# Start-up reordering of a raw-semaphore GRU + FFN kernel: load order and load semaphores, first gate matmuls, PE warm-up, and the schedule of early input products and weight splitting

A Trainium2 kernel in raw Bass, reviewed for correctness before it was run.

## The reference

~~~python
import numpy as np
import jax
import jax.numpy as jnp
def _softmax(x, axis=-1):
    return jax.nn.softmax(x, axis=axis)
def _gelu(x):
    return jax.nn.gelu(x, approximate=True)
def _silu(x):
    return jax.nn.silu(x)
def _sigmoid(x):
    return jax.nn.sigmoid(x)
def _layernorm(x, axis=-1, eps=1e-05):
    m = jnp.mean(x, axis=axis, keepdims=True)
    v = jnp.var(x, axis=axis, keepdims=True)
    return (x - m) / jnp.sqrt(v + eps)
def _scatter_add(tgt, idx, src, axis=0):
    return tgt.at[idx].add(src)
def _segment_sum(src, seg, n):
    return jax.ops.segment_sum(src, seg, n)
kernel_name = 'mk_adaln_ffn_d1_seqx_r8_ed85ca'
def setup_inputs(seed: int=0):
    np.random.seed(seed)
    _w = jnp.asarray
    def _rec_inputs():
        import jax
        import jax.numpy as jnp
        _rk = jax.random.key(seed)
        x = -1.394e-06 + 0.9999 * jax.random.normal(jax.random.fold_in(_rk, 1), (32, 32, 256), jnp.float32)
        _lenS = 32 - jax.random.randint(jax.random.fold_in(_rk, 7), (32,), 0, max(1, 32 // 4) + 1, jnp.int32)
        _lenS2 = 32 - jax.random.randint(jax.random.fold_in(_rk, 8), (32,), 0, max(1, 32 // 4) + 1, jnp.int32)
        cond_2048 = -0.00499425 + 1.0058 * jax.random.normal(jax.random.fold_in(_rk, 11), (32, 256), jnp.float32)
        return (x, cond_2048)
    x, cond_2048 = _rec_inputs()
    def _L0_cond_setup():
        import jax, jax.numpy as jnp
        import numpy as np
        B, T, D = (16, 128, 256)
        key = jax.random.key(seed)
        k0, k1, k2, k3 = jax.random.split(key, 4)
        scale = 1.0 / np.sqrt(D)
        return {'initial_state': jax.random.normal(k0, (B, D), jnp.float32), 'inputs': jax.random.normal(k1, (B, T, D), jnp.float32), 'W_ih': jax.random.normal(k2, (D, 3 * D), jnp.float32) * scale, 'W_hh': jax.random.normal(k3, (D, 3 * D), jnp.float32) * scale, 'b_ih': jnp.zeros((3 * D,), jnp.float32), 'b_hh': jnp.zeros((3 * D,), jnp.float32)}
    _L0_cond_all = _L0_cond_setup()
    _L0_cond_in = {k: v for k, v in _L0_cond_all.items() if k in ('W_ih', 'W_hh', 'b_ih', 'b_hh')}
    del _L0_cond_all
    def _L0_ffn_setup():
        import jax, jax.numpy as jnp
        import numpy as np
        H = 256
        I = 128
        K = 8
        E = 128
        TOPK = 4
        EPS = 1e-08
        key = jax.random.key(seed)
        ks = jax.random.split(key, 10)
        s = 0.02
        return {'x': jax.random.normal(ks[0], (4, 256, H), jnp.float32), 'w_router': jax.random.normal(ks[1], (H, E), jnp.float32) * s, 'w_gate': jax.random.normal(ks[2], (H, K * I), jnp.float32) * s, 'w_up': jax.random.normal(ks[3], (H, K * I), jnp.float32) * s, 'w_down': jax.random.normal(ks[4], (I, H), jnp.float32) * s, 'amplitudes': jax.random.normal(ks[5], (E, K, 2), jnp.float32) * 0.1, 'expert_scale': jnp.ones((E,), jnp.float32), 'shared_w_gate': jax.random.normal(ks[6], (H, 2 * I), jnp.float32) * s, 'shared_w_up': jax.random.normal(ks[7], (H, 2 * I), jnp.float32) * s, 'shared_w_down': jax.random.normal(ks[8], (2 * I, H), jnp.float32) * s}
    _L0_ffn_all = _L0_ffn_setup()
    _L0_ffn_in = {k: v for k, v in _L0_ffn_all.items() if k in ('w_router', 'w_gate', 'w_up', 'w_down', 'amplitudes', 'expert_scale', 'shared_w_gate', 'shared_w_up', 'shared_w_down')}
    del _L0_ffn_all
    return {'x': x, 'cond_2048': cond_2048, 'L0_cond_W_ih': _L0_cond_in['W_ih'], 'L0_cond_W_hh': _L0_cond_in['W_hh'], 'L0_cond_b_ih': _L0_cond_in['b_ih'], 'L0_cond_b_hh': _L0_cond_in['b_hh'], 'L0_ffn_w_router': _L0_ffn_in['w_router'], 'L0_ffn_w_gate': _L0_ffn_in['w_gate'], 'L0_ffn_w_up': _L0_ffn_in['w_up'], 'L0_ffn_w_down': _L0_ffn_in['w_down'], 'L0_ffn_amplitudes': _L0_ffn_in['amplitudes'], 'L0_ffn_expert_scale': _L0_ffn_in['expert_scale'], 'L0_ffn_shared_w_gate': _L0_ffn_in['shared_w_gate'], 'L0_ffn_shared_w_up': _L0_ffn_in['shared_w_up'], 'L0_ffn_shared_w_down': _L0_ffn_in['shared_w_down']}
def reference(x, cond_2048, L0_cond_W_ih, L0_cond_W_hh, L0_cond_b_ih, L0_cond_b_hh, L0_ffn_w_router, L0_ffn_w_gate, L0_ffn_w_up, L0_ffn_w_down, L0_ffn_amplitudes, L0_ffn_expert_scale, L0_ffn_shared_w_gate, L0_ffn_shared_w_up, L0_ffn_shared_w_down):
    import jax
    import jax.numpy as jnp
    def _L0_cond_ref(initial_state, inputs, W_ih, W_hh, b_ih, b_hh):
        import jax, jax.numpy as jnp
        import numpy as np
        B, T, D = (16, 128, 256)
        def cell(h, x):
            gi = x @ W_ih + b_ih
            gh = h @ W_hh + b_hh
            i_r, i_z, i_n = jnp.split(gi, 3, axis=-1)
            h_r, h_z, h_n = jnp.split(gh, 3, axis=-1)
            r = jax.nn.sigmoid(i_r + h_r)
            z = jax.nn.sigmoid(i_z + h_z)
            n = jnp.tanh(i_n + r * h_n)
            h_new = (1.0 - z) * n + z * h
            return (h_new, h_new)
        xs = jnp.swapaxes(inputs, 0, 1)
        _, hs = jax.lax.scan(cell, initial_state, xs)
        return jnp.swapaxes(hs, 0, 1)
    def _L0_ffn_ref(x, w_router, w_gate, w_up, w_down, amplitudes, expert_scale, shared_w_gate, shared_w_up, shared_w_down):
        import jax, jax.numpy as jnp
        import numpy as np
        H = 256
        I = 128
        K = 8
        E = 128
        TOPK = 4
        EPS = 1e-08
        B, S, _ = x.shape
        T = B * S
        xt = x.reshape(T, H)
        probs = jax.nn.softmax(xt @ w_router, axis=-1)
        topk_p, topk_idx = jax.lax.top_k(probs, TOPK)
        topk_w = topk_p / (jnp.sum(topk_p, axis=-1, keepdims=True) + EPS)
        gate = (xt @ w_gate).reshape(T, K, I)
        up = (xt @ w_up).reshape(T, K, I)
        basis = jax.nn.silu(gate) * up
        p = amplitudes[..., 0] ** 2 + amplitudes[..., 1] ** 2
        mix = p / (jnp.sum(p, axis=-1, keepdims=True) + EPS)
        mix_sel = mix[topk_idx]
        mixed = jnp.einsum('tek,tki->tei', mix_sel, basis)
        down = jnp.einsum('tei,ih->teh', mixed, w_down)
        coeff = topk_w * expert_scale[topk_idx]
        out = jnp.einsum('teh,te->th', down, coeff)
        shared = jax.nn.silu(xt @ shared_w_gate) * (xt @ shared_w_up) @ shared_w_down
        out = out + shared
        return out.reshape(B, S, H)
    x = x + _L0_ffn_ref(_L0_cond_ref(cond_2048, x, L0_cond_W_ih, L0_cond_W_hh, L0_cond_b_ih, L0_cond_b_hh), L0_ffn_w_router, L0_ffn_w_gate, L0_ffn_w_up, L0_ffn_w_down, L0_ffn_amplitudes, L0_ffn_expert_scale, L0_ffn_shared_w_gate, L0_ffn_shared_w_up, L0_ffn_shared_w_down)
    return x
_drawn_inputs = setup_inputs
def setup_inputs(seed=0):
    import zlib
    import numpy as np
    out = dict(_drawn_inputs(seed))
    spreads = {'L0_cond_b_ih': (0.0, 0.8), 'L0_cond_b_hh': (0.0, 0.8), 'L0_ffn_expert_scale': (1.0, 0.6)}
    factors = {'cond_2048': 8.0,
     'L0_cond_W_ih': 8.0,
     'L0_cond_W_hh': 8.0,
     'L0_ffn_w_router': 8.0,
     'L0_ffn_w_gate': 8.0,
     'L0_ffn_w_up': 8.0,
     'L0_ffn_w_down': 8.0,
     'L0_ffn_amplitudes': 8.0,
     'L0_ffn_shared_w_gate': 8.0,
     'L0_ffn_shared_w_up': 8.0,
     'L0_ffn_shared_w_down': 8.0}
    for name, (base, spread) in spreads.items():
        noise = np.random.default_rng([zlib.crc32(name.encode()), seed]).standard_normal(out[name].shape)
        drawn = base * np.exp(spread * noise) if base else spread * noise
        out[name] = jnp.asarray(drawn.astype(out[name].dtype))
    for name, factor in factors.items():
        out[name] = (out[name] * factor).astype(out[name].dtype)
    return out
~~~

## The kernel before

This version passed the check below.

Parts that the change does not touch are left out, as marked.

~~~python
from contextlib import ExitStack
import concourse.bass as bass
from concourse import mybir
F32 = mybir.dt.float32
F32R = mybir.dt.float32r
BF16 = mybir.dt.bfloat16
ALU = mybir.AluOpType
ACT = mybir.ActivationFunctionType
B, T, D = 32, 32, 256
P = 128
Q = 32
NJ = P // Q
FJ = D // NJ
KB = D // P
TC = P // B
NC = T // TC
E, K, I = 128, 8, 128
TOPK, EPS = 4, 1e-8
UW = 256
NU = K * I // UW + 1
NB = 3
LOWEST, HIGHEST = -3.0e38, 3.0e38
HN, R, Z, IN = 0, FJ, 2 * FJ, 3 * FJ
WARM = 16
SKEW = 2
EARLY = [4, 5, 6, 7, 10, 11, 14, 15, 18, 19, 22, 23, 26, 27, 30, 31]
EARLY_PAIRS = [[1], [2], [3], [4, 5], [6], [7]]
TURN_PAIR = {0: 2, 2: 4, 3: 6}
KEEP_PAIR_SCALAR = {0: 2}
KEEP_PAIR_VECTOR = {2: 4, 3: 6}
HI_AT = [(0, 0), (0, 0), (0, 2), (2, 4), (4, 6), (6, 8), (8, 10)]
LO_VECTOR_AT = [[], [], [], [], [3], [], [7], [9]]
LO_POOL_AT = [[], [], [0], [1], [2], [4], [5, 6], [8]]
NE = len(EARLY)
def build(nc, x, cond, w_ih, w_hh, b_ih, b_hh, w_router, w_gate, w_up, w_down, amplitudes, expert_scale,
          sw_gate, sw_up, sw_down, out):
    with ExitStack() as ctx:
        def sb(name, shape, dt=F32):
            return ctx.enter_context(nc.sbuf_tensor(name, shape, dt))
        def bank(name):
            return ctx.enter_context(nc.psum_tensor(name, [P, 512], F32))
        def sem(name):
            return ctx.enter_context(nc.semaphore(name))
        whh = sb("whh", [P, KB, 3 * D])
        wih = sb("wih", [P, KB, 3 * D])
        wraw = sb("wraw", [P, KB, 2, UW * NU])
        whi = sb("whi", [P, KB, 2, UW * NU], F32R)
        wlo = sb("wlo", [P, KB, 2, UW * NU], F32R)
        rraw = sb("rraw", [P, KB, E])
        wrouter = sb("wrouter", [P, KB, 2, E], F32R)
        draw = sb("draw", [P, 3, D])
# ... lines 52 to 57 left out
        early = sb("early", [P, NE, 4 * FJ])
        empty = sb("empty", [P, 2 * P], BF16)
        pick4 = sb("pick4", [NJ, NJ, Q])
        ident = sb("ident", [P, P])
# ... lines 62 to 68 left out
        xT = sb("xT", [P, NC, KB, TC * B])
        xtok = sb("xtok", [P, NC, D])
        h0 = sb("h0", [P, FJ])
        hT0 = sb("hT0", [P, FJ])
# ... lines 73 to 101 left out
        quarter = sb("quarter", [P, 2 * I])
        mixed = sb("mixed", [P, I])
        dhi = sb("dhi", [P, 2, 3, P], F32R)
        dlo = sb("dlo", [P, 2, 3, P], F32R)
        ot = sb("ot", [P, 2, D])
        gates = [bank("gates0"), bank("gates1")]
        unit_bank = [bank(f"unit{n}") for n in range(NB)]
        route = bank("route")
        turned = bank("turned")
        down = bank("down")
        LOGITS, EMT, COEF = slice(0, 2 * E), slice(2 * E, 3 * E), slice(3 * E, 3 * E + K)
        last_turned, last_down = gates[1], gates[0]
        early_bank = unit_bank + [turned, down]
        scaled_up = qc[:, 0:2 * UW].rearrange("p (n c) -> p n c", n=2)
        ld_bias = sem("ld_bias")
        ld_wih = sem("ld_wih")
        ld_whh = sem("ld_whh")
        ld_h0 = sem("ld_h0")
        ld_x = [sem(f"ld_x{pair}") for pair in range(NC // 2)]
        ld_mix = sem("ld_mix")
        ld_routed = [sem(f"ld_routed{pair}") for pair in range(2)]
        ld_shared = sem("ld_shared")
        ld_router = sem("ld_router")
        ld_down = sem("ld_down")
        zeroed = sem("zeroed")
        const_ready = sem("const_ready")
        omz_ready = sem("omz_ready")
        empty_ready = sem("empty_ready")
        lx_ready = sem("lx_ready")
        tail_mix = sem("tail_mix")
        bias_step = sem("bias_step")
        mix_step = sem("mix_step")
        x_raised = sem("x_raised")
        x_turned = sem("x_turned")
        x_pair_turned = sem("x_pair_turned")
        bias_raised = sem("bias_raised")
        bias_ready = sem("bias_ready")
        early_raised = sem("early_raised")
# ... lines 140 to 175 left out
        stored = [sem("stored0"), sem("stored1")]
        TOPK_STEPS = 7
        MIX_STEPS = 5
        PIECES = [(u, s) for u in range(NU) for s in range(KB)]
        LO_VECTOR = sum(LO_VECTOR_AT, [])
        LO_POOL = sum(LO_POOL_AT, [])
        LAST = NC - 1
        block = ctx.enter_context(nc.Block())
        def pairs(w):
            return w.rearrange("(p s) n -> p s n", s=KB)
        def natural(tile, columns):
            return tile[:, columns].rearrange("p (c s) -> p c s", s=KB)
        def by_block(tile, a):
            return tile[:, :, a].rearrange("p (s c) -> p c s", s=KB)
        def unit_order(p):
            return list(range(NU)) if p < NC - 1 else [NU - 1] + list(range(NU - 1))
        def load_x(queue, c0, c1):
            for c in range(c0, c1):
                queue.dma_start(xtok[:, c, :], x.rearrange("b (c t) d -> b c t d", t=TC)[:, c]).then_inc(ld_x[c // 2], 16)
        def x_block(t, s):
            return xT[:, t // TC, s, B * (t % TC):B * (t % TC + 1)]
        @block.sync
        def _(sp):
            load_x(sp, 0, 1)
            for s in range(KB):
                sp.dma_start(wih[:, s, :], pairs(w_ih)[:, s, :]).then_inc(ld_wih, 16)
            sp.dma_start(whh[:, :, 0:D], pairs(w_hh)[:, :, 2 * D:3 * D]).then_inc(ld_whh, 16)
            sp.dma_start(whh[:, :, D:3 * D], pairs(w_hh)[:, :, 0:2 * D]).then_inc(ld_whh, 16)
            load_x(sp, 2, NC)
            sp.dma_start(rraw[:, :, :], pairs(w_router)).then_inc(ld_router, 16)
            for pair in range(2):
                cols = slice(2 * UW * pair, 2 * UW * (pair + 1))
                for a, w in enumerate((w_gate, w_up)):
                    sp.dma_start(wraw[:, :, a, cols], pairs(w)[:, :, cols])\
                        .then_inc(ld_routed[pair], 16)
            for a, w in enumerate((sw_gate, sw_up)):
                sp.dma_start(wraw[:, :, a, K * I:K * I + 2 * I], pairs(w))\
                    .then_inc(ld_shared, 16)
            sp.dma_start(amp[:, :, :], amplitudes).then_inc(ld_mix, 16)
            sp.dma_start(scale_e[:, :], expert_scale.rearrange("(e o) -> e o", o=1)).then_inc(ld_mix, 16)
            sp.dma_start(draw[:, 0, :], w_down).then_inc(ld_down, 16)
            sp.dma_start(draw[:, 1:3, :], sw_down.rearrange("(s p) n -> p s n", p=P)).then_inc(ld_down, 16)
            def store(p):
                sp.wait_ge(out_ready, p + 1)
                sp.dma_start(out.rearrange("b (c t) d -> c b t d", t=TC)[p], ot[:, p % 2, :])\
                    .then_inc(stored[p % 2], 16)
            for p in range(NC):
                store(p)
            for parity in range(2):
                sp.wait_ge(stored[parity], 16 * (NC // 2))
        @block.gpsimd
        def _(pool):
# ... lines 228 to 265 left out
            def lo_piece(i):
# ... lines 267 to 269 left out
                for a in range(2):
                    last = pool.tensor_tensor(wlo[:, s, a, cols], wraw[:, s, a, cols], whi[:, s, a, cols].bitcast(F32),
                                              ALU.subtract)
                last.then_inc(w_lo_pool, 1)
            def lo_down():
                pool.wait_ge(w_hi, len(PIECES) + 2)
                for a in range(3):
                    last = pool.tensor_tensor(dlo_w[:, a, :], draw[:, a, :], dhi_w[:, a, :].bitcast(F32), ALU.subtract)
                last.then_inc(w_lo_pool, 1)
            def mixing(f):
                p, k = f // TC, f % TC
# ... lines 281 to 285 left out
            for c in range(NC):
                for k in range(TC):
                    t = TC * c + k
                    halves(t)
                    if t < len(LO_POOL_AT):
                        for i in LO_POOL_AT[t]:
                            lo_piece(i)
                    if t == TC + SKEW + 4:
                        lo_down()
                    mixing(t - TC - SKEW)
            for f in range(T - TC - SKEW, TC * LAST):
                mixing(f)
            scale_basis(LAST - 1, 1)
            add_basis(LAST - 1)
            scaled = q[:, LAST % 2, :]
            pool.wait_ge(q_ready, NU * LAST + 3)
            pool.tensor_tensor(half[:, 0:2 * I], scaled[:, 0:2 * I], scaled[:, 2 * I:4 * I], ALU.add)\
                .then_inc(tail_mix, 1)
            pool.wait_ge(tail_mix, 1)
            pool.wait_ge(q_ready, NU * LAST + 4)
            pool.tensor_tensor(quarter[:, :], half[:, 0:2 * I], scaled[:, 4 * I:6 * I], ALU.add).then_inc(tail_mix, 1)
        @block.scalar
        def _(act):
            load_x(act, 1, 2)
            for name, dst in ((b_ih, bi4), (b_hh, bh4)):
                act.dma_start(dst[:, :, :], name.rearrange("(g j c) -> j g c", g=3, j=NJ)).then_inc(ld_bias, 16)
            act.dma_start(h0[:, :], cond.rearrange("b (j c) -> j b c", j=NJ)).then_inc(ld_h0, 16)
            def keep_bias():
                act.wait_ge(bias_raised, 1)
                act.activation(bias[:, :], down[:, 0:4 * FJ], ACT.Copy).then_inc(bias_ready, 1)
            def load_gates(t):
                if t == 2:
                    act.wait_ge(bias_ready, 1)
                if t == EARLY[0]:
                    act.wait_ge(early_hn, 1)
                if t in EARLY:
                    act.wait_ge(early_ready, EARLY.index(t) // 2 + 1)
                act.activation(gates[t % 2][:, 0:4 * FJ], early[:, EARLY.index(t), :] if t in EARLY else bias[:, :],
                               ACT.Copy).then_inc(gates_loaded, 1)
            def keep_x_pair(c):
                act.wait_ge(x_raised, c + 2)
                act.activation(xT[:, c:c + 2, :, :].rearrange("p c s (t b) -> p (c s) t b", t=TC),
                               route[:, 0:4 * P].rearrange("p (a b t) -> p a t b", a=2 * KB, t=TC), ACT.Copy)\
                    .then_inc(x_pair_turned, 1)
            def tanh_rz(t):
                act.wait_ge(gates_ready, t + 1)
                act.activation(trz[:, :], gates[t % 2][:, R:R + 2 * FJ], ACT.Tanh, scale=0.5).then_inc(rz_ready, 1)
                act.wait_ge(rz_ready, t + 1)
                act.activation(by_block(sc_mul, 1), natural(trz, slice(FJ, 2 * FJ)), ACT.Copy, bias=0.5, scale=-0.5)\
# ... lines 335 to 341 left out
            def hi_pieces(first, end):
                for u, s in PIECES[first:end]:
                    cols = slice(UW * u, UW * (u + 1))
                    act.wait_ge(ld_routed[u // 2] if u < NU - 1 else ld_shared, 16 * 2)
                    act.activation(whi[:, s, :, cols], wraw[:, s, :, cols], ACT.Copy).then_inc(w_hi, 1)
            def hi_down():
# ... lines 348 to 362 left out
            def scale_up(u):
# ... lines 364 to 370 left out
                for k in range(2):
                    last = act.activation(scaled_up[:, u % 2, I * k:I * (k + 1)],
                                          unit_bank[n % NB][:, UW + I * k:UW + I * (k + 1)], ACT.Copy,
                                          scale=coef[:, LAST % 2, 2 * u + k:2 * u + k + 1])
                last.then_inc(up_scaled, 1)
            def hi_turned(p, source, parts, step):
                act.wait_ge(turned_ready, step)
# ... lines 378 to 381 left out
            def prepare(t):
# ... lines 383 to 386 left out
                if t in KEEP_PAIR_SCALAR:
                    keep_x_pair(KEEP_PAIR_SCALAR[t])
                if t < len(HI_AT):
                    hi_pieces(*HI_AT[t])
            def slot(f):
                p, k = f // TC, f % TC
# ... lines 393 to 400 left out
                elif k == 2:
                    tanh_gate(NU * p + 1)
                    copy_emT(p)
                    if p >= 1:
                        hi_turned(p - 1, turned, slice(0, 3), p)
                elif k == 3:
                    tanh_gate(NU * p + 2)
# ... lines 408 to 416 left out
                    prepare(t)
                    slot(t - TC - SKEW)
            for f in range(T - TC - SKEW, TC * LAST):
                slot(f)
            tanh_gate(NU * LAST - 1)
            softmax_exp(LAST)
            tanh_gate(NU * LAST)
            copy_emT(LAST)
            for u in range(NU - 1):
                scale_up(u)
                tanh_gate(NU * LAST + 1 + u)
                if u == 0:
                    hi_turned(LAST, last_turned, slice(1, 3), LAST)
                if u == 1:
                    hi_turned(LAST - 1, turned, slice(0, 3), LAST + 1)
            hi_turned(LAST, last_turned, slice(0, 1), LAST + 2)
        @block.tensor
        def _(pe):
            def spread_bias(dst):
                for j in range(NJ):
                    last = pe.matmul(dst[Q * j:Q * (j + 1), 0:4 * FJ], pick4[:, j, :], bsum[:, :],
                                     start=True, stop=True, skip_group_check=True)
                return last
            def turn_x(c, dst, half):
                pe.wait_ge(ld_x[c // 2], 32)
                for s in range(KB):
                    last = pe.transpose(dst[:, 2 * P * half + P * s:2 * P * half + P * (s + 1)],
                                        xtok[:, c, :].rearrange("p (f s) -> p s f", s=KB)[:, s, :], ident[:, :])
                last.then_inc(x_raised, 1)
            def wait_x(t):
                c = t // TC
                if c < 2:
                    pe.wait_ge(x_turned, c + 1)
                elif c < 4:
                    pe.wait_ge(x_pair_turned, 1)
                else:
                    pe.wait_ge(x_turned, c // 2 + 1)
            def x_part(t):
                g = gates[t % 2]
                if t < 2 or t % TC == 0 or t - 1 in EARLY:
                    wait_x(t)
                if t >= 2:
                    pe.wait_ge(gates_loaded, t - 1)
                if t == 0:
                    pe.wait_ge(ld_wih, 32)
                for s in range(KB):
                    for j in range(NJ):
                        pe.matmul(g[Q * j:Q * (j + 1), R:4 * FJ], x_block(t, s),
                                  wih[:, s, :].rearrange("p (g j c) -> p j g c", g=3, j=NJ)[:, j],
                                  start=False, stop=False, skip_group_check=True)
            def early_x_pair(n):
                dst = early_bank[n % len(early_bank)]
                if n == 0:
                    pe.wait_ge(bias_ready, 1)
                if n >= len(early_bank):
                    pe.wait_ge(early_ready, n - len(early_bank) + 1)
                for a, t in enumerate(EARLY[2 * n:2 * n + 2]):
                    wait_x(t)
                    for s in range(KB):
                        for j in range(NJ):
                            last = pe.matmul(dst[Q * j:Q * (j + 1), 4 * FJ * a + R:4 * FJ * (a + 1)], x_block(t, s),
                                             wih[:, s, :].rearrange("p (g j c) -> p j g c", g=3, j=NJ)[:, j],
                                             start=(s == 0), stop=(s == KB - 1), skip_group_check=True)
                last.then_inc(early_raised, 1)
            def turn_x_pair(c):
                wait_x(TC * (c - 1))
                turn_x(c, route, 0)
                turn_x(c + 1, route, 1)
            def h_part(t):
                pe.wait_ge(hT_ready, t + 1)
                if t in EARLY:
                    pe.wait_ge(gates_loaded, t - 1)
                g = gates[t % 2]
                if t == 0:
                    pe.wait_ge(ld_whh, 32)
                for s in range(KB):
                    for j in range(NJ):
                        st = hT0[:, B * s:B * (s + 1)] if t == 0 else hT[:, (t - 1) // TC % 2, s, (t - 1) % TC, :]
                        last = pe.matmul(g[Q * j:Q * (j + 1), HN:HN + 3 * FJ], st,
                                         whh[:, s, :].rearrange("p (g j c) -> p j g c", g=3, j=NJ)[:, j],
                                         start=False, stop=(s == KB - 1), skip_group_check=True)
                last.then_inc(gates_ready, 1)
            def three(dst, p, cols, blocks):
                for s in blocks:
                    for n, (st, w) in enumerate(((hThi, whi), (hThi, wlo), (hTlo, whi))):
                        last = pe.matmul(dst, st[:, p % 3, s, :, :].rearrange("p b t -> p (b t)"), w[:, s, :, cols],
                                         start=(s == 0 and n == 0), stop=(s == KB - 1 and n == 2))
                return last
            def logits(p):
                pe.wait_ge(hThi_ready, TC * (p + 1))
                if p == 0:
                    pe.wait_ge(w_lo, 1)
                else:
                    pe.wait_ge(coef_ready, p)
                for s in range(KB):
                    pe.matmul(route[:, LOGITS], hThi[:, p % 3, s, :, :].rearrange("p b t -> p (b t)"),
                              wrouter[:, s, :, :].rearrange("p a e -> p (a e)"),
                              start=(s == 0), stop=False, skip_group_check=True)
                pe.wait_ge(hTlo_ready, TC * (p + 1))
                for s in range(KB):
                    last = pe.matmul(route[:, 0:E], hTlo[:, p % 3, s, :, :].rearrange("p b t -> p (b t)"),
                                     wrouter[:, s, 0, :], start=False, stop=(s == KB - 1), skip_group_check=True)
                last.then_inc(logits_ready, 1)
            def unit(n, blocks):
                p = n // NU
                u = unit_order(p)[n % NU]
                if p == 0:
                    for s in blocks:
                        i = PIECES.index((u, s))
                        if i in LO_VECTOR:
                            pe.wait_ge(w_lo, LO_VECTOR.index(i) + 2)
                        else:
                            pe.wait_ge(w_lo_pool, LO_POOL.index(i) + 1)
                if n >= NB and 0 in blocks:
                    pe.wait_ge(q_ready, n - NB + 1)
                last = three(unit_bank[n % NB][:, :].rearrange("p (g n) -> p g n", g=2), p,
                             slice(UW * u, UW * (u + 1)), blocks)
                if KB - 1 in blocks:
                    last.then_inc(unit_ready, 1)
            def turn_em(p):
                pe.wait_ge(topk_step, TOPK_STEPS * p + 5)
                pe.transpose(route[:, EMT], em[:, :], ident[:, :]).then_inc(emT_turned, 1)
            def coefficients(p):
                if p == 0:
                    pe.wait_ge(mix_step, 6)
                pe.wait_ge(emT_ready, p + 1)
                pe.matmul(route[:, COEF], emT[:, :], mix[:, :], start=True, stop=True).then_inc(coef_psum, 1)
            def turn_hidden(p):
                pe.wait_ge(q_ready, NU * (p + 1))
                pe.wait_ge(pool_mix, MIX_STEPS * (p + 1))
                if p >= 1:
                    pe.wait_ge(dlo_ready, p)
                pe.transpose(turned[:, 0:P], mixed[:, :], ident[:, :])
                pe.transpose(turned[:, P:2 * P], shared[:, p % 2, 0:P], ident[:, :])
                pe.transpose(turned[:, 2 * P:3 * P], shared[:, p % 2, P:2 * P], ident[:, :]).then_inc(turned_ready, 1)
            def project(p):
                if p == 0:
# ... lines 554 to 557 left out
                for a in range(3):
                    for n, (st, w) in enumerate(((dhi, dhi_w), (dhi, dlo_w), (dlo, dhi_w))):
                        last = pe.matmul(down[:, 0:D], st[:, p % 2, a, :], w[:, a, :],
                                         start=(a == 0 and n == 0), stop=(a == 2 and n == 2))
                last.then_inc(down_ready, 1)
            def last_shared_turned():
                pe.wait_ge(q_ready, NU * LAST + 1)
                for a in range(1, 3):
                    last = pe.transpose(last_turned[:, P * a:P * (a + 1)], shared[:, LAST % 2, P * (a - 1):P * a],
                                        ident[:, :])
                last.then_inc(turned_ready, 1)
            def last_shared_projected():
                pe.wait_ge(dlo_last, 1)
                for a in range(1, 3):
                    for n, (st, w) in enumerate(((dhi, dhi_w), (dhi, dlo_w), (dlo, dhi_w))):
                        pe.matmul(last_down[:, 0:D], st[:, LAST % 2, a, :], w[:, a, :],
                                  start=(a == 1 and n == 0), stop=False, skip_group_check=True)
            def last_mixed_turned():
                pe.wait_ge(tail_mix, 2)
                for n, part in enumerate((quarter[:, 0:I], quarter[:, I:2 * I], q[:, LAST % 2, 6 * I:7 * I],
                                          q[:, LAST % 2, 7 * I:8 * I])):
                    if n == 2:
                        pe.wait_ge(q_ready, NU * NC)
                    last = pe.matmul(last_turned[:, 0:P], part, ident[:, :], start=(n == 0), stop=(n == 3))
                last.then_inc(turned_ready, 1)
            def last_mixed_projected():
                pe.wait_ge(dhi_ready, LAST + 2)
                for n, (st, w) in enumerate(((dhi, dhi_w), (dhi, dlo_w), (dlo, dhi_w))):
                    if n == 2:
                        pe.wait_ge(dlo_last, 2)
                    last = pe.matmul(last_down[:, 0:D], st[:, LAST % 2, 0, :], w[:, 0, :],
                                     start=False, stop=(n == 2), skip_group_check=True)
                last.then_inc(down_ready, 1)
            def prepare(t):
                if t < len(EARLY_PAIRS):
                    for n in EARLY_PAIRS[t]:
                        early_x_pair(n)
                if t in TURN_PAIR:
                    turn_x_pair(TURN_PAIR[t])
# ... lines 597 to 601 left out
                        pe.wait_ge(x_turned, 4)
                    if k == 0:
                        logits(p)
                        unit(NU * p, range(KB))
                        unit(NU * p + 1, [0])
                    if k == 1:
                        unit(NU * p + 1, [1])
                        unit(NU * p + 2, range(KB))
                    if k == 2:
                        turn_em(p)
                        if p >= 1:
                            turn_hidden(p - 1)
                        unit(NU * p + 3, range(KB))
                        coefficients(p)
                    if k == 3:
                        if p >= 1:
                            project(p - 1)
                        unit(NU * p + 4, range(KB))
            def keep_warm(count):
                for _ in range(count):
                    pe.matmul(turned[:, 0:2 * P], empty[:, 0:P], empty[:, :], start=True, stop=True)
            pe.wait_ge(empty_ready, 1)
            keep_warm(WARM)
            pe.wait_ge(const_ready, 2)
            pe.wait_ge(bias_step, 3)
            for dst in (down, gates[0], gates[1]):
                last = spread_bias(dst)
                if dst is down:
                    last.then_inc(bias_raised, 1)
            turn_x(0, route, 0)
            turn_x(1, unit_bank[2], 0)
            keep_warm(3)
            x_part(0)
            x_part(1)
            early_x_pair(0)
            for c in range(NC):
                for k in range(TC):
                    t = TC * c + k
                    h_part(t)
                    if 1 <= t < T - 1 and t + 1 not in EARLY:
                        x_part(t + 1)
                    prepare(t)
                    filler(t - TC - SKEW)
            for f in range(T - TC - SKEW, TC * LAST):
                filler(f)
            n = NU * LAST
            logits(LAST)
            unit(n, range(KB))
            unit(n + 1, range(KB))
            turn_em(LAST)
            unit(n + 2, [0])
            coefficients(LAST)
            last_shared_turned()
# ... lines 655 to 663 left out
        def _(dve):
            dve.memset(empty[:, :], 0.0).then_inc(empty_ready, 1)
            dve.memset(pick4[:, :, :], 0.0).then_inc(zeroed, 1)
            dve.memset(ident[:, :], 0.0).then_inc(zeroed, 1)
# ... lines 668 to 676 left out
            dve.wait_ge(zeroed, 5)
            def keep_x(c):
                dve.wait_ge(x_raised, c + 1)
                dve.tensor_copy(xT[:, c, :, :].rearrange("p s (t b) -> p s t b", t=TC),
                                (route, unit_bank[2])[c][:, 0:2 * P].rearrange("p (s b t) -> p s t b", s=KB, t=TC))\
                    .then_inc(x_turned, 1)
            def keep_x_pair(c):
                dve.wait_ge(x_raised, c + 2)
                dve.tensor_copy(xT[:, c:c + 2, :, :].rearrange("p c s (t b) -> p (c s) t b", t=TC),
                                route[:, 0:4 * P].rearrange("p (a b t) -> p a t b", a=2 * KB, t=TC))\
                    .then_inc(x_turned, 1)
            def keep_early(n):
                dve.wait_ge(early_raised, n + 1)
                if n == 0:
                    dve.wait_ge(bias_ready, 1)
                dve.tensor_tensor(early[:, 2 * n:2 * n + 2, R:4 * FJ],
                                  early_bank[n % len(early_bank)][:, :].rearrange("p (a c) -> p a c", a=2)[:, :, R:4 * FJ],
                                  bias[:, R:4 * FJ].rearrange("p (o c) -> p o c", o=1).to_broadcast([P, 2, 3 * FJ]),
                                  ALU.add).then_inc(early_ready, 1)
            keep_x(0)
            keep_x(1)
            dve.wait_ge(ld_h0, 16)
            dve.transpose(hT0[:, :].rearrange("p (s b) -> p s b", s=KB), h0[:, :].rearrange("p (c s) -> p s c", s=KB)).then_inc(hT_ready, 1)
            dve.tensor_scalar(hhalf[:, :], h0[:, :], 0.5, None, ALU.mult).then_inc(hhalf_ready, 1)
            keep_early(0)
            def gru_step(t):
                c, k = t // TC, t % TC
                g = gates[t % 2]
                dve.wait_ge(rz_ready, t + 1)
                dve.scalar_tensor_tensor(out=m[:, :], in0=trz[:, 0:FJ], scalar=1.0, in1=g[:, HN:HN + FJ],
                                         op0=ALU.add, op1=ALU.mult).then_inc(m_ready, 1)
                dve.wait_ge(m_ready, t + 1)
                dve.scalar_tensor_tensor(out=pre[:, :], in0=m[:, :], scalar=0.5, in1=g[:, IN:IN + FJ],
                                         op0=ALU.mult, op1=ALU.add).then_inc(pre_ready, 1)
                dve.wait_ge(hhalf_ready, t + 1)
                dve.scalar_tensor_tensor(out=by_block(sc_add, 1), in0=natural(trz, slice(FJ, 2 * FJ)), scalar=1.0,
                                         in1=natural(hhalf, slice(0, FJ)),
                                         op0=ALU.add, op1=ALU.mult).then_inc(blend_ready, 1)
                dve.wait_ge(blend_ready, t + 1)
                dve.wait_ge(n_ready, t + 1)
                dve.tensor_tensor_scan(sc_out[:, :, :].rearrange("p f a -> p (f a)"),
                                       sc_mul[:, :, :].rearrange("p f a -> p (f a)"),
                                       sc_add[:, :, :].rearrange("p f a -> p (f a)"),
# ... lines 720 to 735 left out
            def mixing_table(step):
                if step == 0:
                    dve.wait_ge(ld_mix, 32)
                else:
                    dve.wait_ge(mix_step, step)
                if step == 0:
# ... lines 742 to 748 left out
                elif step == 4:
                    dve.reciprocal(prec[:, :], prec[:, :]).then_inc(mix_step, 1)
                else:
                    dve.tensor_scalar(mix[:, :], pk[:, :], prec[:, :], scale_e[:, :], ALU.mult, ALU.mult)\
                        .then_inc(mix_step, 1)
# ... lines 754 to 760 left out
            def gated_q(n):
# ... lines 762 to 764 left out
                if n % NU == 0 and p >= 2:
                    dve.wait_ge(pool_mix, MIX_STEPS * (p - 2) + 2)
                dst = q[:, p % 2, UW * u:UW * (u + 1)] if u < NU - 1 else shared[:, p % 2, :]
                dve.scalar_tensor_tensor(out=dst, in0=p1[:, n % 2, :], scalar=0.5, in1=unit_bank[n % NB][:, UW:2 * UW],
                                         op0=ALU.mult, op1=ALU.mult).then_inc(q_ready, 1)
            def scaled_q(u):
# ... lines 771 to 797 left out
                dve.scalar_tensor_tensor(out=den[:, :], in0=exsum[:, :], scalar=EPS, in1=sum4[:, :],
                                         op0=ALU.mult, op1=ALU.add).then_inc(topk_step, 1)
            def topk_rec(p):
                dve.wait_ge(topk_step, TOPK_STEPS * p + 6)
                dve.reciprocal(rec[:, :], den[:, :]).then_inc(topk_step, 1)
            def scale_coefficients(p):
                dve.wait_ge(topk_step, TOPK_STEPS * (p + 1))
                dve.wait_ge(coef_psum, p + 1)
                dve.tensor_scalar(coef[:, p % 2, :], route[:, COEF], rec[:, :], 0.5 if p == LAST else 1.0,
                                  ALU.mult, ALU.mult).then_inc(coef_ready, 1)
            def lo_turned(p, source, parts, step):
                dve.wait_ge(dhi_ready, step)
                dve.tensor_tensor(dlo[:, p % 2, parts, :],
                                  source[:, 0:3 * P].rearrange("p (a b) -> p a b", a=3)[:, parts],
                                  dhi[:, p % 2, parts, :].bitcast(F32), ALU.subtract)\
                    .then_inc(dlo_ready if p < LAST else dlo_last, 1)
            def residual(p, source):
                dve.wait_ge(down_ready, p + 1)
                dve.wait_ge(ld_x[p // 2], 32)
                if p >= 2:
                    dve.wait_ge(stored[p % 2], 16 * (p // 2))
                dve.tensor_tensor(ot[:, p % 2, :], source[:, 0:D], xtok[:, p, :], ALU.add).then_inc(out_ready, 1)
            def prepare(t):
                if t < len(EARLY_PAIRS):
                    for n in EARLY_PAIRS[t]:
                        keep_early(n)
                if t in KEEP_PAIR_VECTOR:
                    keep_x_pair(KEEP_PAIR_VECTOR[t])
                if t == 2:
                    lo_router()
                if t < len(LO_VECTOR_AT):
                    for i in LO_VECTOR_AT[t]:
                        lo_piece(i)
            def slot(f):
                p, k = f // TC, f % TC
                if p < 0:
                    return
# ... lines 835 to 860 left out
                elif k == 2:
                    gated_p1(NU * p + 1)
                    if p >= 1:
                        lo_turned(p - 1, turned, slice(0, 3), p)
                    gated_q(NU * p + 1)
                    scale_coefficients(p)
                elif k == 3:
# ... lines 868 to 871 left out
                    if 1 <= p < LAST - 1:
                        residual(p - 1, down)
            for c in range(NC):
                for k in range(TC):
# ... lines 876 to 891 left out
            gated_q(n)
            residual(LAST - 2, down)
            scale_coefficients(LAST)
            for u in range(NU - 1):
# ... lines 896 to 899 left out
                if u == 1:
                    lo_turned(LAST - 1, turned, slice(0, 3), LAST + 1)
            residual(LAST - 1, down)
            lo_turned(LAST, last_turned, slice(0, 1), LAST + 2)
            residual(LAST, last_down)
_INS = ['x', 'cond_2048', 'L0_cond_W_ih', 'L0_cond_W_hh', 'L0_cond_b_ih', 'L0_cond_b_hh', 'L0_ffn_w_router',
        'L0_ffn_w_gate', 'L0_ffn_w_up', 'L0_ffn_w_down', 'L0_ffn_amplitudes', 'L0_ffn_expert_scale',
        'L0_ffn_shared_w_gate', 'L0_ffn_shared_w_up', 'L0_ffn_shared_w_down']
_OUT = ((B, T, D), 'float32')
def kernel(**inputs):
# ... lines 910 to 912 left out
    from concourse.bass_utils import run_bass_kernel_spmd as _run
    nc = _bacc.Bacc("TRN2", target_bir_lowering=False, num_devices=1)
    arrays, args = {}, []
    for name in _INS:
        a = _np.ascontiguousarray(inputs[name])
        arrays[f"in_{name}_dram"] = a
        args.append(nc.dram_tensor(f"in_{name}_dram", a.shape, _mybir.dt.from_np(a.dtype), kind="ExternalInput").ap())
    shape, dtype = _OUT
    out = nc.dram_tensor("out_0_dram", shape, _mybir.dt.from_np(_np.dtype(dtype)), kind="ExternalOutput").ap()
# ... lines 922 to 925 left out
~~~

## The change

The change shortens the time before the first recurrence step. The first x chunk gets its own load semaphore, and the input projection of step 0 starts on the first half of `wih` while the second half is still loading. Bulk loads wait until the critical ones are under way. Early input products and the weight hi/lo splitting move one step later and are rebalanced between VectorE and GpSimd. Extra warm-up matmuls fill the PE gaps, and two of them zero the gate banks so that the bias can be accumulated there.

~~~diff
--- before.py
+++ after.py
@@ -23,15 +23,15 @@
 HN, R, Z, IN = 0, FJ, 2 * FJ, 3 * FJ
 WARM = 16
 SKEW = 2
 EARLY = [4, 5, 6, 7, 10, 11, 14, 15, 18, 19, 22, 23, 26, 27, 30, 31]
-EARLY_PAIRS = [[1], [2], [3], [4, 5], [6], [7]]
+EARLY_PAIRS = [[0], [1], [2], [3], [4, 5], [6, 7]]
 TURN_PAIR = {0: 2, 2: 4, 3: 6}
 KEEP_PAIR_SCALAR = {0: 2}
 KEEP_PAIR_VECTOR = {2: 4, 3: 6}
-HI_AT = [(0, 0), (0, 0), (0, 2), (2, 4), (4, 6), (6, 8), (8, 10)]
-LO_VECTOR_AT = [[], [], [], [], [3], [], [7], [9]]
-LO_POOL_AT = [[], [], [0], [1], [2], [4], [5, 6], [8]]
+HI_AT = [(0, 0), (0, 0), (0, 0), (0, 2), (2, 4), (4, 6), (6, 8), (8, 10)]
+LO_VECTOR_AT = [[], [], [], [], [2], [4], [5], [8]]
+LO_POOL_AT = [[], [], [], [0], [1], [3], [6], [7], [9]]
 NE = len(EARLY)
 def build(nc, x, cond, w_ih, w_hh, b_ih, b_hh, w_router, w_gate, w_up, w_down, amplitudes, expert_scale,
           sw_gate, sw_up, sw_down, out):
     with ExitStack() as ctx:
@@ -116,8 +116,9 @@
         ld_bias = sem("ld_bias")
         ld_wih = sem("ld_wih")
         ld_whh = sem("ld_whh")
         ld_h0 = sem("ld_h0")
+        ld_x_first = sem("ld_x_first")
         ld_x = [sem(f"ld_x{pair}") for pair in range(NC // 2)]
         ld_mix = sem("ld_mix")
         ld_routed = [sem(f"ld_routed{pair}") for pair in range(2)]
         ld_shared = sem("ld_shared")
@@ -190,9 +191,9 @@
         def unit_order(p):
             return list(range(NU)) if p < NC - 1 else [NU - 1] + list(range(NU - 1))
         def load_x(queue, c0, c1):
             for c in range(c0, c1):
-                queue.dma_start(xtok[:, c, :], x.rearrange("b (c t) d -> b c t d", t=TC)[:, c]).then_inc(ld_x[c // 2], 16)
+                queue.dma_start(xtok[:, c, :], x.rearrange("b (c t) d -> b c t d", t=TC)[:, c]).then_inc(ld_x[c // 2] if c else ld_x_first, 16)
         def x_block(t, s):
             return xT[:, t // TC, s, B * (t % TC):B * (t % TC + 1)]
         @block.sync
         def _(sp):
@@ -200,8 +201,9 @@
             for s in range(KB):
                 sp.dma_start(wih[:, s, :], pairs(w_ih)[:, s, :]).then_inc(ld_wih, 16)
             sp.dma_start(whh[:, :, 0:D], pairs(w_hh)[:, :, 2 * D:3 * D]).then_inc(ld_whh, 16)
             sp.dma_start(whh[:, :, D:3 * D], pairs(w_hh)[:, :, 0:2 * D]).then_inc(ld_whh, 16)
+            sp.wait_ge(ld_wih, 16)
             load_x(sp, 2, NC)
             sp.dma_start(rraw[:, :, :], pairs(w_router)).then_inc(ld_router, 16)
             for pair in range(2):
                 cols = slice(2 * UW * pair, 2 * UW * (pair + 1))
@@ -305,12 +307,12 @@
             pool.wait_ge(q_ready, NU * LAST + 4)
             pool.tensor_tensor(quarter[:, :], half[:, 0:2 * I], scaled[:, 4 * I:6 * I], ALU.add).then_inc(tail_mix, 1)
         @block.scalar
         def _(act):
-            load_x(act, 1, 2)
             for name, dst in ((b_ih, bi4), (b_hh, bh4)):
                 act.dma_start(dst[:, :, :], name.rearrange("(g j c) -> j g c", g=3, j=NJ)).then_inc(ld_bias, 16)
             act.dma_start(h0[:, :], cond.rearrange("b (j c) -> j b c", j=NJ)).then_inc(ld_h0, 16)
+            load_x(act, 1, 2)
             def keep_bias():
                 act.wait_ge(bias_raised, 1)
                 act.activation(bias[:, :], down[:, 0:4 * FJ], ACT.Copy).then_inc(bias_ready, 1)
             def load_gates(t):
@@ -431,15 +433,15 @@
                     hi_turned(LAST - 1, turned, slice(0, 3), LAST + 1)
             hi_turned(LAST, last_turned, slice(0, 1), LAST + 2)
         @block.tensor
         def _(pe):
-            def spread_bias(dst):
+            def spread_bias(dst, fresh):
                 for j in range(NJ):
                     last = pe.matmul(dst[Q * j:Q * (j + 1), 0:4 * FJ], pick4[:, j, :], bsum[:, :],
-                                     start=True, stop=True, skip_group_check=True)
+                                     start=fresh, stop=True, skip_group_check=True)
                 return last
             def turn_x(c, dst, half):
-                pe.wait_ge(ld_x[c // 2], 32)
+                pe.wait_ge(ld_x_first if c == 0 else ld_x[c // 2], 16 if c < 2 else 32)
                 for s in range(KB):
                     last = pe.transpose(dst[:, 2 * P * half + P * s:2 * P * half + P * (s + 1)],
                                         xtok[:, c, :].rearrange("p (f s) -> p s f", s=KB)[:, s, :], ident[:, :])
                 last.then_inc(x_raised, 1)
@@ -450,17 +452,17 @@
                 elif c < 4:
                     pe.wait_ge(x_pair_turned, 1)
                 else:
                     pe.wait_ge(x_turned, c // 2 + 1)
-            def x_part(t):
+            def x_part(t, blocks=range(KB)):
                 g = gates[t % 2]
                 if t < 2 or t % TC == 0 or t - 1 in EARLY:
                     wait_x(t)
                 if t >= 2:
                     pe.wait_ge(gates_loaded, t - 1)
-                if t == 0:
-                    pe.wait_ge(ld_wih, 32)
-                for s in range(KB):
+                for s in blocks:
+                    if t == 0:
+                        pe.wait_ge(ld_wih, 16 * (s + 1))
                     for j in range(NJ):
                         pe.matmul(g[Q * j:Q * (j + 1), R:4 * FJ], x_block(t, s),
                                   wih[:, s, :].rearrange("p (g j c) -> p j g c", g=3, j=NJ)[:, j],
                                   start=False, stop=False, skip_group_check=True)
@@ -616,25 +618,28 @@
                     if k == 3:
                         if p >= 1:
                             project(p - 1)
                         unit(NU * p + 4, range(KB))
-            def keep_warm(count):
+            def keep_warm(count, dst=turned):
                 for _ in range(count):
-                    pe.matmul(turned[:, 0:2 * P], empty[:, 0:P], empty[:, :], start=True, stop=True)
+                    pe.matmul(dst[:, 0:2 * P], empty[:, 0:P], empty[:, :], start=True, stop=True, skip_group_check=True)
             pe.wait_ge(empty_ready, 1)
             keep_warm(WARM)
+            keep_warm(1, gates[0])
+            keep_warm(1, gates[1])
             pe.wait_ge(const_ready, 2)
             pe.wait_ge(bias_step, 3)
-            for dst in (down, gates[0], gates[1]):
-                last = spread_bias(dst)
-                if dst is down:
-                    last.then_inc(bias_raised, 1)
+            spread_bias(down, True).then_inc(bias_raised, 1)
+            spread_bias(gates[0], False)
+            spread_bias(gates[1], False)
             turn_x(0, route, 0)
+            keep_warm(6)
+            x_part(0, [0])
             turn_x(1, unit_bank[2], 0)
+            keep_warm(4)
+            x_part(0, [1])
+            x_part(1)
             keep_warm(3)
-            x_part(0)
-            x_part(1)
-            early_x_pair(0)
             for c in range(NC):
                 for k in range(TC):
                     t = TC * c + k
                     h_part(t)
@@ -693,13 +698,12 @@
                                   early_bank[n % len(early_bank)][:, :].rearrange("p (a c) -> p a c", a=2)[:, :, R:4 * FJ],
                                   bias[:, R:4 * FJ].rearrange("p (o c) -> p o c", o=1).to_broadcast([P, 2, 3 * FJ]),
                                   ALU.add).then_inc(early_ready, 1)
             keep_x(0)
-            keep_x(1)
             dve.wait_ge(ld_h0, 16)
             dve.transpose(hT0[:, :].rearrange("p (s b) -> p s b", s=KB), h0[:, :].rearrange("p (c s) -> p s c", s=KB)).then_inc(hT_ready, 1)
             dve.tensor_scalar(hhalf[:, :], h0[:, :], 0.5, None, ALU.mult).then_inc(hhalf_ready, 1)
-            keep_early(0)
+            keep_x(1)
             def gru_step(t):
                 c, k = t // TC, t % TC
                 g = gates[t % 2]
                 dve.wait_ge(rz_ready, t + 1)
@@ -812,9 +816,12 @@
                                   dhi[:, p % 2, parts, :].bitcast(F32), ALU.subtract)\
                     .then_inc(dlo_ready if p < LAST else dlo_last, 1)
             def residual(p, source):
                 dve.wait_ge(down_ready, p + 1)
-                dve.wait_ge(ld_x[p // 2], 32)
+                if p >= 2:
+                    dve.wait_ge(ld_x[p // 2], 32)
+                else:
+                    dve.wait_ge(ld_x_first if p == 0 else ld_x[0], 16)
                 if p >= 2:
                     dve.wait_ge(stored[p % 2], 16 * (p // 2))
                 dve.tensor_tensor(ot[:, p % 2, :], source[:, 0:D], xtok[:, p, :], ALU.add).then_inc(out_ready, 1)
             def prepare(t):
~~~

## The check

The check is the build for the chip, then a run in the instruction-level simulator with its race detector on. The run must end, and the outputs must be finite and agree with the reference within bounds. The ways it can end:

A. it passes
B. a data race: two accesses to the same memory (SBUF, PSUM or DRAM) that nothing orders, a PSUM bank conflict among them
C. a semaphore race: a wait that different increments can meet, or an increment or clear that is not ordered with a wait and can change what the wait sees
D. deadlock or hang: instructions wait on each other for ever, whether the build finds the cycle, the simulator stops, or the run times out
E. NaN or inf turns up in an output or on the way
F. wrong values: finite, but they differ from the reference by more than the check allows
G. a read of memory that was never written or still holds another tile's data, or an access out of bounds
H. the build refuses the kernel: no space, an operand or instruction that the hardware rules do not allow, or a check of the builder such as low-precision accumulation
I. the chip stops the program with an error

## The review, before the run

**Load semaphores (highest risk).** The SP queue issues two DMAs, `wih[:, 0, :]` and `wih[:, 1, :]`, back to back. Each does `.then_inc(ld_wih, 16)`, and nothing waits between them.

- Before, the only visible wait on `ld_wih` was for 32, which needs both DMAs in full.
- Now `pe.wait_ge(ld_wih, 16 * (s + 1))` waits for 16 at s = 0 and then reads `wih[:, 0, :]`. The new `sp.wait_ge(ld_wih, 16)` waits on the same partial count.
- Each DMA raises the semaphore in parts as its engines finish. The Trainium skill's DMA page says completion is not FIFO per issuing engine, and that two in-flight DMAs sharing a semaphore can fill each other's count.
- With 10 increments from the first DMA and 6 from the second, the count is 16 while part of `wih[:, 0, :]` is still in flight. The second DMA alone also reaches 16.
- The SP wait guards no data, but it is just as ambiguous.
- Nothing else orders the first DMA before `x_part(0, [0])`. `wait_x(0)` covers only `xT`.

The rest of the visible kernel avoids this pattern. `ld_x` and `ld_routed` have one semaphore per pair and are awaited at their full total. `stored` is split by parity, with one store in flight on each. `ld_wih` is the place that deserves the least trust.

**x semaphores.** Chunk 0 raises only `ld_x_first`, awaited at 16. Chunk 1 alone raises `ld_x[0]`, awaited at 16. Later pairs still total 32. `turn_x` and `residual` both follow this split. Safe.

**Gate banks.** `keep_warm(1, gates[0])` and its twin write zeros with `start=True` over columns 0:256 on all partitions, and 4*FJ = 256. `spread_bias(..., False)` then finds the bits set and adds the bias to zero. `x_part` and `h_part` continue without start. No other engine touches these banks yet. Safe.

**Other PSUM.**
- The warm-up matmuls into `turned` finish in PE order before early pair 3 uses that bank.
- `down` is overwritten by pair 4, after `early_x_pair(0)` has waited for `bias_ready`.
- `route` and `unit_bank[2]` are rewritten only after `x_turned >= 2`, so after both `keep_x` reads.

**Early pairs.**
- Pairs 2 and 3 need `x_pair_turned >= 1`, from ACT at t=0.
- Pairs 4 and 5 run at t=4 and need `x_turned >= 3`, from DVE at t=2.
- Pairs 6 and 7 run at t=5 and need 4, from DVE at t=3.
- Bank reuse by pairs 5, 6 and 7 needs `early_ready` 1, 2 and 3, all raised earlier. PE and DVE use the same list, and the order has no cycle.

**Moved `keep_x(1)`.** It needs `x_raised >= 2` from `turn_x(1)`. PE reaches that after `x_part(0, [0])`, which needs only `keep_x(0)` and `ld_wih` at 16. PE first needs `x_turned >= 2` in `prepare(0)`. No deadlock.

**Weight pieces.**
- VectorE takes [2,4,5,8] and GpSimd takes [0,1,3,6,7,9]; together they cover 0 to 9 once each.
- Every lo piece is scheduled at or after its hi piece: 8 on VectorE at t=7 with hi at t=7, and 9 on GpSimd at t=8.
- The visible PE waits use `.index`, so they follow the new lists.
- PE needs pieces 0–2 at t=6, 3–5 at t=7, 6–7 at t=8 and 8–9 at t=9; all are available.
- The call site of `hi_down` is not shown. It must still follow piece 9 for the `w_hi` counts to keep their meaning.

**Numerics, shapes, uninitialised reads.** For the steps outside `EARLY`, accumulation per gate is still bias, then x, then h. `empty` is zeroed before PE reads it, and no shape changed.

The remaining doubt is whether the detector treats two DMAs of one queue as ordered. The author's habit of full-total waits, and the documented lack of FIFO completion, suggest it does not.

A 0.22, B 0.10, C 0.58, D 0.03, E 0.01, F 0.02, G 0.02, H 0.01, I 0.01.

Forecast: C

## The result

The version failed with a semaphore race.

~~~text
SemaphoreRace: SP (I-58) waits for semaphore $101 ld_wih >= 16, which can be met by SP (I-53) (incremented it to 16) and also by SP (I-54) (incremented it to 32): on hardware the wait may pass after either.
~~~

## The repair

A later version passed the same check. Against the failing version:

~~~diff
--- before.py
+++ after.py
@@ -108,19 +108,19 @@
         unit_bank = [bank(f"unit{n}") for n in range(NB)]
         route = bank("route")
         turned = bank("turned")
         down = bank("down")
         LOGITS, EMT, COEF = slice(0, 2 * E), slice(2 * E, 3 * E), slice(3 * E, 3 * E + K)
         last_turned, last_down = gates[1], gates[0]
         early_bank = unit_bank + [turned, down]
         scaled_up = qc[:, 0:2 * UW].rearrange("p (n c) -> p n c", n=2)
         ld_bias = sem("ld_bias")
-        ld_wih = sem("ld_wih")
+        ld_wih = [sem(f"ld_wih{s}") for s in range(KB)]
         ld_whh = sem("ld_whh")
         ld_h0 = sem("ld_h0")
         ld_x_first = sem("ld_x_first")
         ld_x = [sem(f"ld_x{pair}") for pair in range(NC // 2)]
         ld_mix = sem("ld_mix")
         ld_routed = [sem(f"ld_routed{pair}") for pair in range(2)]
         ld_shared = sem("ld_shared")
         ld_router = sem("ld_router")
         ld_down = sem("ld_down")
@@ -193,22 +193,22 @@
         def load_x(queue, c0, c1):
             for c in range(c0, c1):
                 queue.dma_start(xtok[:, c, :], x.rearrange("b (c t) d -> b c t d", t=TC)[:, c]).then_inc(ld_x[c // 2] if c else ld_x_first, 16)
         def x_block(t, s):
             return xT[:, t // TC, s, B * (t % TC):B * (t % TC + 1)]
         @block.sync
         def _(sp):
             load_x(sp, 0, 1)
             for s in range(KB):
-                sp.dma_start(wih[:, s, :], pairs(w_ih)[:, s, :]).then_inc(ld_wih, 16)
+                sp.dma_start(wih[:, s, :], pairs(w_ih)[:, s, :]).then_inc(ld_wih[s], 16)
             sp.dma_start(whh[:, :, 0:D], pairs(w_hh)[:, :, 2 * D:3 * D]).then_inc(ld_whh, 16)
             sp.dma_start(whh[:, :, D:3 * D], pairs(w_hh)[:, :, 0:2 * D]).then_inc(ld_whh, 16)
-            sp.wait_ge(ld_wih, 16)
+            sp.wait_ge(ld_wih[0], 16)
             load_x(sp, 2, NC)
             sp.dma_start(rraw[:, :, :], pairs(w_router)).then_inc(ld_router, 16)
             for pair in range(2):
                 cols = slice(2 * UW * pair, 2 * UW * (pair + 1))
                 for a, w in enumerate((w_gate, w_up)):
                     sp.dma_start(wraw[:, :, a, cols], pairs(w)[:, :, cols])\
                         .then_inc(ld_routed[pair], 16)
             for a, w in enumerate((sw_gate, sw_up)):
                 sp.dma_start(wraw[:, :, a, K * I:K * I + 2 * I], pairs(w))\
@@ -455,19 +455,19 @@
                     pe.wait_ge(x_turned, c // 2 + 1)
             def x_part(t, blocks=range(KB)):
                 g = gates[t % 2]
                 if t < 2 or t % TC == 0 or t - 1 in EARLY:
                     wait_x(t)
                 if t >= 2:
                     pe.wait_ge(gates_loaded, t - 1)
                 for s in blocks:
                     if t == 0:
-                        pe.wait_ge(ld_wih, 16 * (s + 1))
+                        pe.wait_ge(ld_wih[s], 16)
                     for j in range(NJ):
                         pe.matmul(g[Q * j:Q * (j + 1), R:4 * FJ], x_block(t, s),
                                   wih[:, s, :].rearrange("p (g j c) -> p j g c", g=3, j=NJ)[:, j],
                                   start=False, stop=False, skip_group_check=True)
             def early_x_pair(n):
                 dst = early_bank[n % len(early_bank)]
                 if n == 0:
                     pe.wait_ge(bias_ready, 1)
                 if n >= len(early_bank):
~~~

## Why

The fault lies in a partial count on a semaphore that two DMAs share. SP issues the two halves of `wih` back to back:

`sp.dma_start(wih[:, s, :], pairs(w_ih)[:, s, :]).then_inc(ld_wih, 16)`

The loop runs for s = 0 and s = 1, and SP waits for nothing between the two. The total is 32. The change then asks for half of that total in two places:

- On SP: `sp.wait_ge(ld_wih, 16)`, placed before `load_x(sp, 2, NC)`.
- On PE: `pe.wait_ge(ld_wih, 16 * (s + 1))`, which asks for 16 at s = 0.

In the simulated order I-53, the DMA of s = 0, brings the count to 16, and I-54, the DMA of s = 1, brings it to 32. Both can still be in flight when the SP wait, I-58, is reached. No line makes the first finish before the second. The value 16 can therefore come from the first DMA, from the second, or from some of each. That is the message: the wait "can be met by SP (I-53) (incremented it to 16) and also by SP (I-54) (incremented it to 32)".

The version before did not show this form in its printed lines. Its visible wait was `pe.wait_ge(ld_wih, 32)`, which is the full total and can be met only when both loads are done.

The repair gives each half its own semaphore:

`ld_wih = [sem(f"ld_wih{s}") for s in range(KB)]`

The DMA raises `ld_wih[s]`. SP waits with `sp.wait_ge(ld_wih[0], 16)` and PE with `pe.wait_ge(ld_wih[s], 16)`. Each semaphore now has one incrementing DMA and one total, 16, so each wait has exactly one meaning. This is a cure, not a way round the check: the half that PE reads is the half whose arrival it has waited for. The later steps, which read both halves, are covered because PE executes `x_part(0, [1])` and its wait on `ld_wih[1]` before `x_part(1)` and the early pairs.

All four changed lines of the repair belong to the cure. The rest of the failing change stayed as it was, and the repaired version passed. So the split of `ld_x_first`, the warm-up into the gate banks, the accumulating `spread_bias`, the later early pairs and the new weight-piece lists are not the cause.

The evidence leaves three things open. The tool named only the SP wait. The PE wait at s = 0 has the same form, but no run shows whether it would be reported by itself. Removing only the SP wait, or repairing only one of the two waits, was not run. Nothing shown says whether the simulated outputs of the failing version were right.

## On a chip

Yes, it could do harm: PE could pass its wait at 16 on a mix of increments from both loads and multiply with bytes of `wih[:, 0, :]` that have not landed, while the SP wait guards no data and would at most release the bulk loads early. This rests on the Trainium skill's DMA page, which reports stale partitions on trn2 when two DMAs in flight shared a semaphore, and on the code; no chip run of this kernel is shown.

## The review in hindsight

The review named the fault and the letter. The deciding step was to compare the new wait values with the total of the shared semaphore: two unwaited DMAs add 32, while the SP wait and the PE wait at s = 0 ask for 16. It then gave a concrete split, 10 increments from one load and 6 from the other, under which the wait passes with data still in flight.

It put the PE wait, which guards data, first. It also called the SP wait "just as ambiguous", and that is the one the tool reported. Its remaining doubt, whether the detector treats two DMAs of one queue as ordered, is answered by the message for the increments of these two DMAs: it does not.

The areas it marked safe, such as the gate banks, the moved `keep_x(1)` and the rebalanced weight pieces, stayed as they were in the version that passed.

## What to carry to other kernels

When a change lets a consumer start on part of a load, add up every increment the semaphore can have received by the time the wait passes. A wait below that total has no fixed meaning if several DMAs are in flight on the semaphore and nothing makes the counted ones finish before the others are issued, even when one queue issued them in order. Give each separately awaited piece its own semaphore and wait for its full count. Apply the same rule to a wait that only paces other loads, since the checker objects to that one too.
